# A change to a kernel

A Trainium2 kernel in raw Bass. Each change is traced through the code before it is run; then its result is given, and at the end why.

## The inputs

From the reference program:

~~~python
kernel_name = 'mk_cond_resid_d4_seqx_r8_d4e739'
~~~

The reference program's inputs, by name, type and shape:

~~~text
x: float32 [16, 128, 128]
cond_8: float32 [16, 8]
L0_cond_weight: float32 [8, 128, 128]
L0_cond_mask: float32 [128, 128]
L0_cond_bias: float32 [128]
L1_cond_skill_gate: float32 [8, 128, 512]
L1_cond_skill_up: float32 [8, 128, 512]
L1_cond_skill_down: float32 [8, 512, 128]
L1_cond_shared_gate: float32 [128, 512]
L1_cond_shared_up: float32 [128, 512]
L1_cond_shared_down: float32 [512, 128]
L2_cond_W_base: float32 [128, 128]
L2_cond_b_base: float32 [128]
L2_cond_As: float32 [8, 16, 128]
L2_cond_Bs: float32 [8, 128, 16]
L3_cond_W_up: float32 [8, 256, 128]
L3_cond_b_up: float32 [8, 256]
L3_cond_W_gate: float32 [8, 256, 128]
L3_cond_b_gate: float32 [8, 256]
L3_cond_W_down: float32 [8, 128, 256]
L3_cond_b_down: float32 [8, 128]
~~~

## The kernel

This version passes the check below. Parts that the changes do not touch are left out, as marked.

~~~python
from contextlib import ExitStack
import concourse.bass as bass
from concourse import mybir
F32 = mybir.dt.float32
F32R = mybir.dt.float32r
I32 = mybir.dt.int32
ALU = mybir.AluOpType
ACT = mybir.ActivationFunctionType
AX = mybir.AxisListType
P = 128
def cond_resid_kernel(
    nc, xT_d, cond_d, condT_d, w0_d, mask_d, bias0_d,
    sk_gate_d, sk_up_d, sk_down_d, sh_gate_d, sh_up_d, sh_down_d,
    wbase_d, bbase_d, lora_a_d, lora_b_d,
    w3_d, b3_d, outT_d,
):
    TOK = xT_d.shape[1]
    B, E = cond_d.shape
    S = TOK // B
    I = sh_gate_d.shape[1]
    NC = I // P
    H3 = w3_d.shape[2] // 3
    NC3 = H3 // P
    GT = 512
    NG = TOK // GT
    BG = GT // S
    TOPK = 2
    PG = BG * TOPK
    NP = B * TOPK
    OI = P // E
    OB = P // OI
    LORA_SCALE = 2.0
    MOE_SCALE = 1.0 / 12
    W3 = 3 * H3
    NB3 = 2 * NC3 + 1
    assert S == P and B * E == P and NG == 4 and NC == 4 and NC3 == 2 and BG == 4
    with ExitStack() as ctx:
        def sb(name, shape, dt=F32):
            return ctx.enter_context(nc.sbuf_tensor(name, shape, dt))
        def sem(name):
            return ctx.enter_context(nc.semaphore(name))
        xT = sb("xT", [P, TOK])
        x_hi = sb("x_hi", [P, TOK], F32R)
        x_lo = sb("x_lo", [P, TOK], F32R)
# ... lines 45 to 50 left out
        delta16 = sb("delta16", [P, OI])
        y_kron = sb("y_kron", [P, B, OI])
        wbotT = sb("wbotT", [P, B, P])
        ident = sb("ident", [P, P])
        biases = sb("biases", [P, 2])
        cond_bc = sb("cond_bc", [P, B, E])
        rev = sb("rev", [P, E])
        rev_i = sb("rev_i", [P, E], I32)
        r_a = sb("r_a", [P, B, E])
        r_b = sb("r_b", [P, B, E])
        r_w = sb("r_w", [P, B, E])
        r_w2 = sb("r_w2", [P, B, E])
        r_s = sb("r_s", [P, 8, B])
        pair_w0 = sb("pair_w0", [P, B, TOPK])
        pair_w1 = sb("pair_w1", [P, B, TOPK])
        pair_w = sb("pair_w", [P, B, TOPK])
        pair_e = sb("pair_e", [P, B, TOPK], I32)
        best_e = sb("best_e", [P, B], I32)
        sh_raw = sb("sh_raw", [P, 3, I])
        sh_hi = sb("sh_hi", [P, 3, I], F32R)
# ... lines 71 to 79 left out
        l2_raw = sb("l2_raw", [P, 3, P])
        l2_hi = sb("l2_hi", [P, 2, P], F32R)
        l2_lo = sb("l2_lo", [P, 2, P], F32R)
        lora_h = sb("lora_h", [P, BG, S])
        w3 = sb("w3", [P, E, W3])
        b3 = sb("b3", [P, E, NB3])
        batch_w3 = sb("batch_w3", [P, BG, W3])
# ... lines 87 to 89 left out
        gu = ctx.enter_context(nc.psum_tensor("gu", [P, 4, GT], F32))
        yy = ctx.enter_context(nc.psum_tensor("yy", [P, 4, GT], F32))
        cond_in, w0_in, mask_in, x_in = sem("cond_in"), sem("w0_in"), sem("mask_in"), sem("x_in")
        shgu_in, shdn_in, l2_in, skill_in, w3_in = (
            sem("shgu_in"), sem("shdn_in"), sem("l2_in"), sem("skill_in"), sem("w3_in"))
        out_stored = sem("out_stored")
        pool_const = sem("pool_const")
        route_step = sem("route_step")
        exp_ready, exp_in_ready, route_ready = sem("exp_ready"), sem("exp_in_ready"), sem("route_ready")
        setup_dve = sem("setup_dve")
        kron_ready, masked_ready = sem("kron_ready"), sem("masked_ready")
        wbot_done, wbot_act, wbot_dve = sem("wbot_done"), sem("wbot_act"), sem("wbot_dve")
        l0_done, x1_done, x1hi_done, x1lo_dve, x1lo_pool = (
            sem("l0_done"), sem("x1_done"), sem("x1hi_done"), sem("x1lo_dve"), sem("x1lo_pool"))
        whi_done, wlo_done = sem("whi_done"), sem("wlo_done")
# ... lines 105 to 109 left out
        ex_gelu_done, ex_prod_done, x2_done = sem("ex_gelu_done"), sem("ex_prod_done"), sem("x2_done")
        l2_hi_done, l2_lo_done, l2_h_done, l2_hs_done, l2_x_done, x3_done = (
            sem("l2_hi_done"), sem("l2_lo_done"), sem("l2_h_done"), sem("l2_hs_done"), sem("l2_x_done"), sem("x3_done"))
        w3_copied, b3_copied = sem("w3_copied"), sem("b3_copied")
        up3_done, gate3_done, dn3_done = sem("up3_done"), sem("gate3_done"), sem("dn3_done")
        silu_done, hid3_done, out_done = sem("silu_done"), sem("hid3_done"), sem("out_done")
        N_SKILL = 3 * E
        N_W3 = 2
        def cols(i, n):
            return bass.ds(i * n, n)
        pair_w_cols = pair_w[:].rearrange("p b k -> p (b k)")
        pair_e_cols = pair_e[:].rearrange("p b k -> p (b k)")
# ... lines 122 to 124 left out
        def _(sp):
            sp.dma_start(cond_rep[:], bass.AP(condT_d.tensor, 0, [[B, E], [0, OI], [1, B]])).then_inc(cond_in, 16)
            sp.dma_start(w0[:], w0_d).then_inc(w0_in, 16)
            for g in range(NG):
                sp.dma_start(xT[:, g * GT:(g + 1) * GT], xT_d[:, g * GT:(g + 1) * GT]).then_inc(x_in, 16)
            sp.dma_start(sh_raw[:, 0, :], sh_gate_d).then_inc(shgu_in, 16)
            sp.dma_start(sh_raw[:, 1, :], sh_up_d).then_inc(shgu_in, 16)
            sp.dma_start(sh_raw[:, 2, :].rearrange("p (c h) -> p c h", c=NC),
                         sh_down_d.rearrange("(c p) h -> p c h", p=P)).then_inc(shdn_in, 16)
            sp.dma_start(l2_raw[:, 0, :], wbase_d).then_inc(l2_in, 16)
            sp.dma_start(l2_raw[:, 1, :], lora_a_d).then_inc(l2_in, 16)
            sp.dma_start(l2_raw[:, 2, :], lora_b_d).then_inc(l2_in, 16)
            for e in range(E):
                sp.dma_start(sk_gu[:, e, 0:I], sk_gate_d[e]).then_inc(skill_in, 16)
                sp.dma_start(sk_gu[:, e, I:2 * I], sk_up_d[e]).then_inc(skill_in, 16)
                sp.dma_start(sk_dn[:, e, :].rearrange("p (c h) -> p c h", c=NC),
                             sk_down_d[e].rearrange("(c p) h -> p c h", p=P)).then_inc(skill_in, 16)
            sp.dma_start(w3[:], w3_d).then_inc(w3_in, 16)
            sp.dma_start(b3[:], b3_d).then_inc(w3_in, 16)
            for g in range(NG):
                sp.wait_ge(out_done, (g + 1) * BG)
                sp.dma_start(outT_d[:, g * GT:(g + 1) * GT], x3T[:, g * GT:(g + 1) * GT]).then_inc(out_stored, 16)
            sp.wait_ge(out_stored, 16 * NG)
        @block.gpsimd
        def _(pool):
            pool.memset(ident[:], 0.0).then_inc(pool_const, 1)
            pool.iota(rev_i[:], [[-1, E]], base=E, channel_multiplier=0).then_inc(pool_const, 1)
            pool.wait_ge(pool_const, 2)
            pool.affine_select(out=ident[:], in_=ident[:], compare_op=ALU.not_equal, fill=1.0, base=0,
                               pattern=[[-1, P]], channel_multiplier=1).then_inc(pool_const, 1)
            for g in range(1, NG):
                c = slice(g * GT, (g + 1) * GT)
                pool.wait_ge(x1hi_done, g + 1)
                pool.tensor_tensor(x_lo[:, c], xT[:, c], x_hi[:, c].bitcast(F32), ALU.subtract).then_inc(x1lo_pool, 1)
        @block.tensor
        def _(pe):
            def split3(out, w_hi, w_lo, m_hi, m_lo, start, stop):
                pe.matmul(out, w_hi, m_hi, start=start, stop=False)
                pe.matmul(out, w_hi, m_lo, start=False, stop=False)
                return pe.matmul(out, w_lo, m_hi, start=False, stop=stop)
            pe.wait_ge(kron_ready, 1)
            pe.wait_ge(masked_ready, 1)
            for ob in range(OB):
                pe.matmul(gu[:, ob // 2, (ob % 2) * B * OI:(ob % 2 + 1) * B * OI], w0[:, ob * P:(ob + 1) * P],
                          y_kron[:].rearrange("p b o -> p (b o)"), start=True, stop=True).then_inc(wbot_done, 1)
            pe.wait_ge(wbot_act, 2)
            pe.wait_ge(wbot_dve, 2)
# ... lines 172 to 177 left out
            def shared_up(g, c, first):
                q = g * NC + c
                tok = bass.ds(g * GT, GT)
                ch = slice(c * P, (c + 1) * P)
                if not (first and c < 2):
                    pe.wait_ge(sh_gelu_done, q - 1)
                split3(gu[:, c % 2, :], sh_hi[:, 0, ch], sh_lo[:, 0, ch], x_hi[:, tok], x_lo[:, tok],
                       True, True).then_inc(sh_g_done, 1)
                if not (first and c < 2):
                    pe.wait_ge(sh_prod_done, q - 1)
                split3(gu[:, 2 + c % 2, :], sh_hi[:, 1, ch], sh_lo[:, 1, ch], x_hi[:, tok], x_lo[:, tok],
                       True, True).then_inc(sh_u_done, 1)
            def shared_down(g, c):
                q = g * NC + c
                ch = slice(c * P, (c + 1) * P)
                pe.wait_ge(sh_hi_done, q + 1)
                pe.wait_ge(sh_lo_done, q + 1)
                out = yy[:, bass.ds(g, 1), :].rearrange("p a n -> p (a n)")
                split3(out, sh_hi[:, 2, ch], sh_lo[:, 2, ch], prod_hi[:, c % 2, :], prod_lo[:, c % 2, :],
                       c == 0, c == NC - 1).then_inc(sh_dn_done, 1)
            def shared_group(g, first):
                pe.wait_ge(x1hi_done, g + 1)
                if first:
                    pe.wait_ge(x1lo_dve, 1)
                else:
                    pe.wait_ge(x1lo_pool, g)
                for c in range(NC):
                    shared_up(g, c, first)
                    if c >= 2:
                        shared_down(g, c - 2)
                    elif not first:
                        shared_down(g - 1, c + NC - 2)
# ... lines 210 to 263 left out
            def lora_out(g):
                pe.wait_ge(l2_hs_done, g + 1)
                pe.matmul(yy[:, 3, :], l2_raw[:, 2, :], lora_h[:].rearrange("p b s -> p (b s)"),
                          start=False, stop=True).then_inc(l2_x_done, 1)
            def expert_group(g, first, l2_first=False):
                for j in range(PG):
                    b, k = g * BG + j // TOPK, j % TOPK
                    if not (first and j == 0):
                        expert_up(b, k, j, first)
                    if j >= 1:
                        jb, jk = (j - 1) // TOPK, (j - 1) % TOPK
                        expert_down(g * BG + jb, jk, jb % 2, first and jb < 2)
                    elif not first:
                        expert_down(g * BG - 1, TOPK - 1, (BG - 1) % 2, False)
                    if not first and j == 4:
                        lora_in(g - 1, l2_first)
                    if not first and j == 6:
                        lora_out(g - 1)
# ... lines 282 to 288 left out
            def up3(b, j, first):
                tok = bass.ds(b * S, S)
                pe.wait_ge(w3_copied, b + 1)
                if first and j < 2:
                    pe.wait_ge(ex_gelu_done, NP)
# ... lines 294 to 304 left out
                for c in range(NC3):
                    mm = pe.matmul(gu[:, 2 + j % 2, c * S:(c + 1) * S], batch_w3[:, j, H3 + c * P:H3 + (c + 1) * P],
                                   xT3(tok), start=True, stop=True)
                mm.then_inc(gate3_done, 1)
            def xT3(tok):
                return x3T[:, tok]
            def down3(b, j, first):
                if first and j < 2:
                    pe.wait_ge(x2_done, B - 1 + j)
                else:
                    pe.wait_ge(out_done, b - 1)
                for c in range(NC3):
                    pe.wait_ge(hid3_done, b * NC3 + c + 1)
                    mm = pe.matmul(yy[:, j % 2, 0:S], batch_w3[:, j, 2 * H3 + c * P:2 * H3 + (c + 1) * P],
                                   hid3[:, j % 2, c * S:(c + 1) * S], start=(c == 0), stop=(c == NC3 - 1))
                mm.then_inc(dn3_done, 1)
            def l3_group(g, first):
                if not first:
                    pe.wait_ge(x3_done, g + 1)
                for j in range(BG):
                    b = g * BG + j
                    up3(b, j, first)
                    if first and j == 0:
                        expert_down(B - 1, TOPK - 1, (B - 1) % 2, False)
                    elif first and j == 2:
                        down3(1, 1, True)
                        lora_in(NG - 1, False)
                    elif j >= 1:
                        down3(b - 1, j - 1, first)
                    else:
                        down3(b - 1, BG - 1, False)
                    if first and j == 3:
                        lora_out(NG - 1)
# ... lines 338 to 342 left out
        def _(act):
            act.dma_start(cond_bc[:].rearrange("p b e -> p (b e)"),
                          bass.AP(cond_d.tensor, 0, [[0, P], [1, B * E]])).then_inc(cond_in, 16)
            act.dma_start(mask[:], bass.AP(mask_d.tensor, 0, [[0, E], [OB * P, OI], [1, OB * P]])).then_inc(mask_in, 16)
            act.dma_start(biases[:, 0:1], bias0_d).then_inc(l2_in, 16)
            act.dma_start(biases[:, 1:2], bbase_d).then_inc(l2_in, 16)
            act.wait_ge(exp_in_ready, 1)
            act.activation(r_b[:], r_a[:], ACT.Exp).then_inc(exp_ready, 1)
            act.wait_ge(shgu_in, 32)
            act.activation(sh_hi[:, 0, :], sh_raw[:, 0, :], ACT.Copy).then_inc(whi_done, 1)
            act.activation(sh_hi[:, 1, :], sh_raw[:, 1, :], ACT.Copy).then_inc(whi_done, 1)
            for k in (0, 2):
                act.wait_ge(wbot_done, 2 * k + 2)
                act.activation(wbotT[:, :, 2 * k * OI:(2 * k + 2) * OI].rearrange("p b (a o) -> p a b o", a=2),
                               gu[:, k, :].rearrange("p (a b o) -> p a b o", a=2, b=B), ACT.Copy).then_inc(wbot_act, 1)
            for g in range(NG):
                c = slice(g * GT, (g + 1) * GT)
                act.wait_ge(x1_done, g + 1)
                act.activation(x_hi[:, c], xT[:, c], ACT.Copy).then_inc(x1hi_done, 1)
                if g == 0:
                    act.wait_ge(shdn_in, 16)
                    act.activation(sh_hi[:, 2, :], sh_raw[:, 2, :], ACT.Copy).then_inc(whi_done, 1)
            act.wait_ge(l2_in, 16 * 5)
            act.activation(l2_hi[:], l2_raw[:, 0:2, :], ACT.Copy).then_inc(whi_done, 1)
            def shared_gelu(q, par, first):
                act.wait_ge(sh_g_done, q + 1)
                if not first:
                    act.wait_ge(sh_prod_done, q - 1)
                act.activation(gelu_s[:, par, :], gu[:, par, :], ACT.Gelu_apprx_tanh).then_inc(sh_gelu_done, 1)
            def shared_hi(q, par, first):
                act.wait_ge(sh_prod_done, q + 1)
                if not first:
                    act.wait_ge(sh_dn_done, q - 1)
                act.activation(prod_hi[:, par, :], prod_s[:, par, :], ACT.Copy).then_inc(sh_hi_done, 1)
            def shared_group(g, first):
                for c in range(NC):
                    shared_gelu(g * NC + c, c % 2, first and c < 2)
                    if not (first and c == 0):
                        shared_hi(g * NC + c - 1, (c - 1) % 2, first and c < 3)
            shared_group(0, True)
            with act.Fori(1, NG) as g:
                shared_group(g, False)
            def copy_down(p, k, first):
                if not first:
                    act.wait_ge(ex_dn_done, p - 1)
                e = act.value_load(pair_e_cols[0:1, bass.ds(p, 1)], min_val=0, max_val=E - 1)
                act.activation(pair_dn[:, k, :], sk_dn[:, bass.ds(e, 1), :].rearrange("p a n -> p (a n)"),
                               ACT.Copy).then_inc(dn_copied, 1)
            def expert_gelu(p, k, first):
                act.wait_ge(ex_g_done, p + 1)
                if not first:
                    act.wait_ge(ex_prod_done, p - 1)
                act.activation(gelu_s[:, k, :], gu[:, k, :], ACT.Gelu_apprx_tanh).then_inc(ex_gelu_done, 1)
            def l2_split(g):
                c = bass.ds(g * GT, GT)
                act.wait_ge(x2_done, (g + 1) * BG)
                act.activation(x_hi[:, c], yT[:, c], ACT.Copy).then_inc(l2_hi_done, 1)
            def expert_group(g, first):
                for j in range(PG):
                    if not (first and j == 0):
                        expert_gelu(g * PG + j - 1, (j - 1) % TOPK, first and j < 3)
                        copy_down(g * PG + j, j % TOPK, first and j < 2)
                    if not first and j == 2:
                        l2_split(g - 1)
            act.wait_ge(route_ready, 1)
            act.wait_ge(skill_in, 16 * N_SKILL)
            copy_down(0, 0, True)
            shared_hi(NG * NC - 1, 1, False)
            expert_group(0, True)
            with act.Fori(1, NG) as g:
                expert_group(g, False)
            def copy_b3(b, j, first):
                if not first:
                    act.wait_ge(out_done, b - BG + 1)
                e = act.value_load(best_e[0:1, bass.ds(b, 1)], min_val=0, max_val=E - 1)
                act.activation(batch_b3[:, j, :], b3[:, bass.ds(e, 1), :].rearrange("p a n -> p (a n)"),
                               ACT.Copy).then_inc(b3_copied, 1)
            def silu3(b, j, first):
                act.wait_ge(up3_done, b + 1)
                act.wait_ge(b3_copied, b + 1)
                if not first:
                    act.wait_ge(hid3_done, (b - 1) * NC3)
                for c in range(NC3):
                    cs = slice(c * S, (c + 1) * S)
                    act.activation(silu_s[:, j % 2, cs], gu[:, j % 2, cs], ACT.Silu,
                                   bias=batch_b3[:, j, c:c + 1]).then_inc(silu_done, 1)
            def l3_group(g, first):
                for j in range(BG):
                    b = g * BG + j
                    copy_b3(b, j, first)
                    if not (first and j == 0):
                        silu3(b - 1, (j - 1) % BG, first and j < 3)
                    if first and j == 0:
                        l2_split(NG - 1)
            act.wait_ge(w3_in, 16 * N_W3)
            expert_gelu(NP - 1, TOPK - 1, False)
# ... lines 439 to 443 left out
        def _(dve):
            step = [0]
            def link(ins):
                step[0] += 1
                ins.then_inc(route_step, 1)
                dve.wait_ge(route_step, step[0])
            def over_e(a):
                return a.rearrange("p (b o) -> p b o", o=1).broadcast_to([P, B, E])
            def over_b(a):
                return a.rearrange("p (o e) -> p o e", o=1).broadcast_to([P, B, E])
            dve.wait_ge(pool_const, 3)
            link(dve.tensor_reduce(delta16[:], ident[:].rearrange("p (k o) -> p o k", o=OI), AX.X, ALU.add))
            link(dve.tensor_copy(rev[:], rev_i[:]))
            dve.wait_ge(cond_in, 32)
            dve.tensor_tensor(y_kron[:], cond_rep[:].rearrange("p (b o) -> p b o", o=1).broadcast_to([P, B, OI]),
                              delta16[:].rearrange("p (b o) -> p b o", b=1).broadcast_to([P, B, OI]),
                              ALU.mult).then_inc(kron_ready, 1)
            cmax, esum, rsum, best, bestr, sec, secr, topr = (r_s[:, i, :] for i in range(8))
            link(dve.tensor_reduce(cmax, cond_bc[:], AX.X, ALU.max))
            dve.tensor_tensor(r_a[:], cond_bc[:], over_e(cmax), ALU.subtract).then_inc(exp_in_ready, 1)
            dve.wait_ge(w0_in, 16)
            dve.wait_ge(mask_in, 16)
            dve.tensor_tensor(w0[:], w0[:], mask[:], ALU.mult).then_inc(masked_ready, 1)
            dve.tensor_scalar(cond_rep2[:], cond_rep[:], LORA_SCALE, None, ALU.mult).then_inc(setup_dve, 1)
            dve.wait_ge(exp_ready, 1)
            link(dve.tensor_tensor(r_w2[:], cond_bc[:], over_e(cmax), ALU.is_equal))
            link(dve.tensor_tensor(r_w2[:], r_w2[:], over_b(rev[:]), ALU.mult))
            link(dve.tensor_reduce(topr, r_w2[:], AX.X, ALU.max))
            link(dve.tensor_scalar(best_e[:], topr, -1.0, float(E), ALU.mult, ALU.add))
            link(dve.tensor_reduce(esum, r_b[:], AX.X, ALU.add))
            link(dve.reciprocal(rsum, esum))
            link(dve.tensor_tensor(r_w[:], r_b[:], over_e(rsum), ALU.mult))
            def wbot_out(k):
                dve.wait_ge(wbot_done, 2 * k + 2)
                dve.tensor_copy(wbotT[:, :, 2 * k * OI:(2 * k + 2) * OI].rearrange("p b (a o) -> p a b o", a=2),
                                gu[:, k, :].rearrange("p (a b o) -> p a b o", a=2, b=B)).then_inc(wbot_dve, 1)
            def w_lo(k, n):
                dve.wait_ge(whi_done, n)
                dve.tensor_tensor(sh_lo[:, k, :], sh_raw[:, k, :], sh_hi[:, k, :].bitcast(F32),
                                  ALU.subtract).then_inc(wlo_done, 1)
            link(dve.tensor_reduce(best, r_w[:], AX.X, ALU.max))
            link(dve.tensor_tensor(r_a[:], r_w[:], over_e(best), ALU.is_equal))
            link(dve.tensor_tensor(r_a[:], r_a[:], over_b(rev[:]), ALU.mult))
            link(dve.tensor_reduce(bestr, r_a[:], AX.X, ALU.max))
            wbot_out(1)
            w_lo(0, 1)
            w_lo(1, 2)
            wbot_out(3)
            dve.wait_ge(l2_in, 16 * 5)
            for g in range(NG):
                c = slice(g * GT, (g + 1) * GT)
                dve.wait_ge(l0_done, g + 1)
                dve.scalar_tensor_tensor(out=xT[:, c], in0=yy[:, g, :], scalar=biases[:, 0:1], in1=xT[:, c],
                                         op0=ALU.add, op1=ALU.add).then_inc(x1_done, 1)
                if g == 0:
                    dve.wait_ge(x1hi_done, 1)
                    dve.tensor_tensor(x_lo[:, c], xT[:, c], x_hi[:, c].bitcast(F32), ALU.subtract).then_inc(x1lo_dve, 1)
            w_lo(2, 3)
            def shared_prod(q, par, first):
                dve.wait_ge(sh_gelu_done, q + 1)
                dve.wait_ge(sh_u_done, q + 1)
                if not first:
                    dve.wait_ge(sh_lo_done, q - 1)
                dve.tensor_tensor(prod_s[:, par, :], gelu_s[:, par, :], gu[:, 2 + par, :],
                                  ALU.mult).then_inc(sh_prod_done, 1)
            def shared_lo(q, par, first):
                dve.wait_ge(sh_hi_done, q + 1)
                if not first:
                    dve.wait_ge(sh_dn_done, q - 1)
                dve.tensor_tensor(prod_lo[:, par, :], prod_s[:, par, :], prod_hi[:, par, :].bitcast(F32),
                                  ALU.subtract).then_inc(sh_lo_done, 1)
            def shared_y(g):
                c = bass.ds(g * GT, GT)
                dve.wait_ge(sh_dn_done, (g + 1) * NC)
                dve.tensor_tensor(yT[:, c], yy[:, bass.ds(g, 1), :].rearrange("p a n -> p (a n)"), xT[:, c],
                                  ALU.add).then_inc(sh_y_done, 1)
            def shared_group(g, first):
                for c in range(NC):
                    shared_prod(g * NC + c, c % 2, first and c < 2)
                    if not (first and c == 0):
                        shared_lo(g * NC + c - 1, (c - 1) % 2, first and c < 3)
                    if not first and c == 2:
                        shared_y(g - 1)
            shared_group(0, True)
            link(dve.tensor_tensor(r_a[:], over_b(rev[:]), over_e(bestr), ALU.is_equal))
            link(dve.scalar_tensor_tensor(out=r_w2[:], in0=r_a[:], scalar=-2.0, in1=r_w[:], op0=ALU.mult, op1=ALU.add))
            link(dve.tensor_reduce(sec, r_w2[:], AX.X, ALU.max))
            link(dve.tensor_tensor(r_a[:], r_w2[:], over_e(sec), ALU.is_equal))
            link(dve.tensor_tensor(r_a[:], r_a[:], over_b(rev[:]), ALU.mult))
            link(dve.tensor_reduce(secr, r_a[:], AX.X, ALU.max))
            link(dve.tensor_scalar(pair_e[:, :, 0], bestr, -1.0, float(E), ALU.mult, ALU.add))
            link(dve.tensor_scalar(pair_e[:, :, 1], secr, -1.0, float(E), ALU.mult, ALU.add))
            link(dve.tensor_tensor(esum, best, sec, ALU.add))
            link(dve.reciprocal(rsum, esum))
            link(dve.tensor_tensor(pair_w0[:, :, 0], best, rsum, ALU.mult))
            link(dve.tensor_tensor(pair_w0[:, :, 1], sec, rsum, ALU.mult))
            link(dve.tensor_scalar(pair_w1[:], pair_w0[:], 1.0 - MOE_SCALE, None, ALU.mult))
            dve.scalar_tensor_tensor(out=pair_w[:], in0=pair_w0[:], scalar=MOE_SCALE, in1=pair_w1[:],
                                     op0=ALU.mult, op1=ALU.add).then_inc(route_ready, 1)
            dve.wait_ge(whi_done, 4)
            dve.tensor_tensor(l2_lo[:], l2_raw[:, 0:2, :], l2_hi[:].bitcast(F32), ALU.subtract).then_inc(wlo_done, 1)
            with dve.Fori(1, NG) as g:
                shared_group(g, False)
            def copy_gu(p, k, first):
                if not first:
                    dve.wait_ge(ex_u_done, p - 1)
                e = dve.value_load(pair_e_cols[0:1, bass.ds(p, 1)], min_val=0, max_val=E - 1)
                dve.tensor_copy(pair_gu[:, k, :], sk_gu[:, bass.ds(e, 1), :].rearrange("p a n -> p (a n)")
                                ).then_inc(gu_copied, 1)
            def expert_prod(p, k, first):
                dve.wait_ge(ex_gelu_done, p + 1)
                dve.wait_ge(ex_u_done, p + 1)
                if first:
                    dve.wait_ge(sh_lo_done, NG * NC)
                else:
                    dve.wait_ge(ex_dn_done, p - 1)
                dve.scalar_tensor_tensor(out=prod_s[:, k, :], in0=gelu_s[:, k, :], scalar=pair_w_cols[:, bass.ds(p, 1)],
                                         in1=gu[:, 2 + k, :], op0=ALU.mult, op1=ALU.mult).then_inc(ex_prod_done, 1)
            def x2_out(b, ypar):
                c = bass.ds(b * S, S)
                dve.wait_ge(ex_dn_done, (b + 1) * TOPK)
                dve.tensor_tensor(yT[:, c], yy[:, ypar, 0:S], yT[:, c], ALU.add).then_inc(x2_done, 1)
            def l2_lo_part(g):
                c = bass.ds(g * GT, GT)
                dve.wait_ge(l2_hi_done, g + 1)
                dve.tensor_tensor(x_lo[:, c], yT[:, c], x_hi[:, c].bitcast(F32), ALU.subtract).then_inc(l2_lo_done, 1)
            def l2_scale(g, first):
                dve.wait_ge(l2_h_done, g + 1)
                if not first:
                    dve.wait_ge(l2_x_done, g)
                dve.tensor_tensor(lora_h[:], yy[:, 2, :].rearrange("p (b s) -> p b s", s=S),
                                  cond_rep2[:, bass.ds(g * BG, BG)].rearrange("p (b o) -> p b o", o=1)
                                  .broadcast_to([P, BG, S]), ALU.mult).then_inc(l2_hs_done, 1)
            def x3_out(g):
                c = bass.ds(g * GT, GT)
                dve.wait_ge(l2_x_done, g + 1)
                dve.scalar_tensor_tensor(out=x3T[:, c], in0=yy[:, 3, :], scalar=biases[:, 1:2], in1=yT[:, c],
                                         op0=ALU.add, op1=ALU.add).then_inc(x3_done, 1)
            def expert_group(g, first, l2_first=False):
                for j in range(PG):
                    p = g * PG + j
                    if not (first and j == 0):
                        copy_gu(p, j % TOPK, first and j < 2)
                        expert_prod(p - 1, (j - 1) % TOPK, first and j < 3)
                    if j % 2 == 1 and not (first and j == 1):
                        x2_out(g * BG + (j - 3) // 2, ((j - 3) // 2) % 2)
                    if not first:
                        if j == 2:
                            l2_lo_part(g - 1)
                        elif j == 5:
                            l2_scale(g - 1, l2_first)
                        elif j == 7:
                            x3_out(g - 1)
            dve.wait_ge(route_ready, 1)
            dve.wait_ge(skill_in, 16 * N_SKILL)
            copy_gu(0, 0, True)
            shared_lo(NG * NC - 1, 1, False)
            shared_y(NG - 1)
            dve.wait_ge(sh_y_done, NG)
            dve.wait_ge(setup_dve, 1)
            expert_group(0, True)
            expert_group(1, False, l2_first=True)
            with dve.Fori(2, NG) as g:
                expert_group(g, False)
            def copy_w3(b, j, first):
                if not first:
                    dve.wait_ge(dn3_done, b - BG + 1)
                e = dve.value_load(best_e[0:1, bass.ds(b, 1)], min_val=0, max_val=E - 1)
                dve.tensor_copy(batch_w3[:, j, :], w3[:, bass.ds(e, 1), :].rearrange("p a n -> p (a n)")
                                ).then_inc(w3_copied, 1)
            def hidden3(b, j, first):
                dve.wait_ge(gate3_done, b + 1)
                dve.wait_ge(b3_copied, b + 1)
                if not first:
                    dve.wait_ge(dn3_done, b - 1)
                for c in range(NC3):
                    cs = slice(c * S, (c + 1) * S)
                    dve.wait_ge(silu_done, b * NC3 + c + 1)
                    dve.scalar_tensor_tensor(out=hid3[:, j % 2, cs], in0=gu[:, 2 + j % 2, cs],
                                             scalar=batch_b3[:, j, NC3 + c:NC3 + c + 1], in1=silu_s[:, j % 2, cs],
                                             op0=ALU.add, op1=ALU.mult).then_inc(hid3_done, 1)
            def out3(b, j):
                c = bass.ds(b * S, S)
                dve.wait_ge(dn3_done, b + 1)
                dve.scalar_tensor_tensor(out=x3T[:, c], in0=yy[:, j % 2, 0:S], scalar=batch_b3[:, j, 2 * NC3:],
                                         in1=x3T[:, c], op0=ALU.add, op1=ALU.add).then_inc(out_done, 1)
            def l3_group(g, first):
                for j in range(BG):
                    b = g * BG + j
                    copy_w3(b, j, first)
                    if first and j == 0:
                        x2_out(B - 1, (B - 1) % 2)
                        l2_lo_part(NG - 1)
                    else:
                        hidden3(b - 1, (j - 1) % BG, first and j < 3)
                    if not (first and j < 2):
                        out3(b - 2, (j - 2) % BG)
                    if first and j == 2:
                        l2_scale(NG - 1, False)
                    if first and j == 3:
                        x3_out(NG - 1)
# ... lines 645 to 652 left out
def kernel(x, cond_8, L0_cond_weight, L0_cond_mask, L0_cond_bias, L1_cond_skill_gate, L1_cond_skill_up,
# ... lines 654 to 659 left out
    B, S, D = x.shape
    E = cond_8.shape[1]
    OI = D // E
    H3 = L3_cond_W_up.shape[1]
    def lay(a, *axes):
        a = np.asarray(a)
        return np.ascontiguousarray(a.transpose(*axes) if axes else a)
    def by_partition(b):
        b = np.asarray(b)
        return np.ascontiguousarray(b.reshape(E, -1, D).transpose(2, 0, 1))
# ... lines 670 to 692 left out
    aps = [nc.dram_tensor(n + "_dram", a.shape, mybir.dt.from_np(a.dtype), kind="ExternalInput").ap() for n, a in ins.items()]
    out = nc.dram_tensor("outT_dram", (D, B * S), F32, kind="ExternalOutput").ap()
# ... lines 695 to 699 left out
~~~

## The check

Each version is built for the chip and then run in the instruction-level simulator with its race detector on. The run must end, and the outputs must be finite and agree with the reference within bounds. A version can fail by a data race, a semaphore race, a deadlock, NaN or inf, wrong values, a read of memory that it has not written, or a refusal by the build. The simulator fills memory that was never written with NaN and refuses most reads of bytes that still belong to an earlier tile.

## Change 1, to the kernel above

~~~diff
--- before.py
+++ after.py
@@ -29,6 +29,7 @@
     NP = B * TOPK
     OI = P // E
     OB = P // OI
+    WARM = 20
     LORA_SCALE = 2.0
     MOE_SCALE = 1.0 / 12
     W3 = 3 * H3
@@ -52,6 +53,7 @@
         y_kron = sb("y_kron", [P, B, OI])
         wbotT = sb("wbotT", [P, B, P])
         ident = sb("ident", [P, P])
+        spare = sb("spare", [P, 1])
         biases = sb("biases", [P, 2])
         cond_bc = sb("cond_bc", [P, B, E])
         rev = sb("rev", [P, E])
@@ -110,7 +112,7 @@
         ex_gelu_done, ex_prod_done, x2_done = sem("ex_gelu_done"), sem("ex_prod_done"), sem("x2_done")
         l2_hi_done, l2_lo_done, l2_h_done, l2_hs_done, l2_x_done, x3_done = (
             sem("l2_hi_done"), sem("l2_lo_done"), sem("l2_h_done"), sem("l2_hs_done"), sem("l2_x_done"), sem("x3_done"))
-        w3_copied, b3_copied = sem("w3_copied"), sem("b3_copied")
+        w3_copied, dn3_copied, b3_copied = sem("w3_copied"), sem("dn3_copied"), sem("b3_copied")
         up3_done, gate3_done, dn3_done = sem("up3_done"), sem("gate3_done"), sem("dn3_done")
         silu_done, hid3_done, out_done = sem("silu_done"), sem("hid3_done"), sem("out_done")
         N_SKILL = 3 * E
@@ -162,6 +164,9 @@
                 pe.matmul(out, w_hi, m_hi, start=start, stop=False)
                 pe.matmul(out, w_hi, m_lo, start=False, stop=False)
                 return pe.matmul(out, w_lo, m_hi, start=False, stop=stop)
+            pe.wait_ge(pool_const, 3)
+            for _ in range(WARM):
+                pe.matmul(yy[:, 0, 0:P], ident[:], ident[:], start=True, stop=True)
             pe.wait_ge(kron_ready, 1)
             pe.wait_ge(masked_ready, 1)
             for ob in range(OB):
@@ -313,6 +318,7 @@
                     pe.wait_ge(x2_done, B - 1 + j)
                 else:
                     pe.wait_ge(out_done, b - 1)
+                pe.wait_ge(dn3_copied, b + 1)
                 for c in range(NC3):
                     pe.wait_ge(hid3_done, b * NC3 + c + 1)
                     mm = pe.matmul(yy[:, j % 2, 0:S], batch_w3[:, j, 2 * H3 + c * P:2 * H3 + (c + 1) * P],
@@ -348,6 +354,7 @@
             act.dma_start(biases[:, 1:2], bbase_d).then_inc(l2_in, 16)
             act.wait_ge(exp_in_ready, 1)
             act.activation(r_b[:], r_a[:], ACT.Exp).then_inc(exp_ready, 1)
+            act.activation(spare[:], r_b[:, 0, 0:1], ACT.Gelu_apprx_tanh)
             act.wait_ge(shgu_in, 32)
             act.activation(sh_hi[:, 0, :], sh_raw[:, 0, :], ACT.Copy).then_inc(whi_done, 1)
             act.activation(sh_hi[:, 1, :], sh_raw[:, 1, :], ACT.Copy).then_inc(whi_done, 1)
@@ -355,15 +362,14 @@
                 act.wait_ge(wbot_done, 2 * k + 2)
                 act.activation(wbotT[:, :, 2 * k * OI:(2 * k + 2) * OI].rearrange("p b (a o) -> p a b o", a=2),
                                gu[:, k, :].rearrange("p (a b o) -> p a b o", a=2, b=B), ACT.Copy).then_inc(wbot_act, 1)
-            for g in range(NG):
+            def x1_hi(g):
                 c = slice(g * GT, (g + 1) * GT)
                 act.wait_ge(x1_done, g + 1)
                 act.activation(x_hi[:, c], xT[:, c], ACT.Copy).then_inc(x1hi_done, 1)
-                if g == 0:
-                    act.wait_ge(shdn_in, 16)
-                    act.activation(sh_hi[:, 2, :], sh_raw[:, 2, :], ACT.Copy).then_inc(whi_done, 1)
-            act.wait_ge(l2_in, 16 * 5)
-            act.activation(l2_hi[:], l2_raw[:, 0:2, :], ACT.Copy).then_inc(whi_done, 1)
+            x1_hi(0)
+            act.wait_ge(shdn_in, 16)
+            act.activation(sh_hi[:, 2, :], sh_raw[:, 2, :], ACT.Copy).then_inc(whi_done, 1)
+            x1_hi(1)
             def shared_gelu(q, par, first):
                 act.wait_ge(sh_g_done, q + 1)
                 if not first:
@@ -379,13 +385,18 @@
                     shared_gelu(g * NC + c, c % 2, first and c < 2)
                     if not (first and c == 0):
                         shared_hi(g * NC + c - 1, (c - 1) % 2, first and c < 3)
+                    if first and 1 <= c <= 2:
+                        x1_hi(c + 1)
             shared_group(0, True)
+            act.wait_ge(l2_in, 16 * 5)
+            act.activation(l2_hi[:], l2_raw[:, 0:2, :], ACT.Copy).then_inc(whi_done, 1)
             with act.Fori(1, NG) as g:
                 shared_group(g, False)
-            def copy_down(p, k, first):
+            def pair_expert(p):
+                return act.value_load(pair_e_cols[0:1, bass.ds(p, 1)], min_val=0, max_val=E - 1)
+            def copy_down(p, k, e, first):
                 if not first:
                     act.wait_ge(ex_dn_done, p - 1)
-                e = act.value_load(pair_e_cols[0:1, bass.ds(p, 1)], min_val=0, max_val=E - 1)
                 act.activation(pair_dn[:, k, :], sk_dn[:, bass.ds(e, 1), :].rearrange("p a n -> p (a n)"),
                                ACT.Copy).then_inc(dn_copied, 1)
             def expert_gelu(p, k, first):
@@ -398,23 +409,29 @@
                 act.wait_ge(x2_done, (g + 1) * BG)
                 act.activation(x_hi[:, c], yT[:, c], ACT.Copy).then_inc(l2_hi_done, 1)
             def expert_group(g, first):
+                e = pair_expert(g * PG + first)
                 for j in range(PG):
                     if not (first and j == 0):
                         expert_gelu(g * PG + j - 1, (j - 1) % TOPK, first and j < 3)
-                        copy_down(g * PG + j, j % TOPK, first and j < 2)
+                        copy_down(g * PG + j, j % TOPK, e, first and j < 2)
+                        if j < PG - 1:
+                            e = pair_expert(g * PG + j + 1)
                     if not first and j == 2:
                         l2_split(g - 1)
             act.wait_ge(route_ready, 1)
             act.wait_ge(skill_in, 16 * N_SKILL)
-            copy_down(0, 0, True)
+            copy_down(0, 0, pair_expert(0), True)
             shared_hi(NG * NC - 1, 1, False)
             expert_group(0, True)
             with act.Fori(1, NG) as g:
                 expert_group(g, False)
-            def copy_b3(b, j, first):
+            def batch_expert(b):
+                return act.value_load(best_e[0:1, bass.ds(b, 1)], min_val=0, max_val=E - 1)
+            def copy_b3(b, j, e, first):
                 if not first:
                     act.wait_ge(out_done, b - BG + 1)
-                e = act.value_load(best_e[0:1, bass.ds(b, 1)], min_val=0, max_val=E - 1)
+                act.activation(batch_w3[:, j, 2 * H3:], w3[:, bass.ds(e, 1), 2 * H3:].rearrange("p a n -> p (a n)"),
+                               ACT.Copy).then_inc(dn3_copied, 1)
                 act.activation(batch_b3[:, j, :], b3[:, bass.ds(e, 1), :].rearrange("p a n -> p (a n)"),
                                ACT.Copy).then_inc(b3_copied, 1)
             def silu3(b, j, first):
@@ -427,11 +444,14 @@
                     act.activation(silu_s[:, j % 2, cs], gu[:, j % 2, cs], ACT.Silu,
                                    bias=batch_b3[:, j, c:c + 1]).then_inc(silu_done, 1)
             def l3_group(g, first):
+                e = batch_expert(g * BG)
                 for j in range(BG):
                     b = g * BG + j
-                    copy_b3(b, j, first)
                     if not (first and j == 0):
                         silu3(b - 1, (j - 1) % BG, first and j < 3)
+                    copy_b3(b, j, e, first)
+                    if j < BG - 1:
+                        e = batch_expert(b + 1)
                     if first and j == 0:
                         l2_split(NG - 1)
             act.wait_ge(w3_in, 16 * N_W3)
@@ -451,28 +471,57 @@
                 return a.rearrange("p (b o) -> p b o", o=1).broadcast_to([P, B, E])
             def over_b(a):
                 return a.rearrange("p (o e) -> p o e", o=1).broadcast_to([P, B, E])
+            cmax, esum, rsum, best, bestr, sec, secr, topr = (r_s[:, i, :] for i in range(8))
+            def top_expert():
+                link(dve.tensor_tensor(r_w2[:], cond_bc[:], over_e(cmax), ALU.is_equal))
+                link(dve.tensor_tensor(r_w2[:], r_w2[:], over_b(rev[:]), ALU.mult))
+                link(dve.tensor_reduce(topr, r_w2[:], AX.X, ALU.max))
+                link(dve.tensor_scalar(best_e[:], topr, -1.0, float(E), ALU.mult, ALU.add))
+            def softmax():
+                dve.wait_ge(exp_ready, 1)
+                link(dve.tensor_reduce(esum, r_b[:], AX.X, ALU.add))
+                link(dve.reciprocal(rsum, esum))
+                link(dve.tensor_tensor(r_w[:], r_b[:], over_e(rsum), ALU.mult))
+            def best_expert():
+                link(dve.tensor_reduce(best, r_w[:], AX.X, ALU.max))
+                link(dve.tensor_tensor(r_a[:], r_w[:], over_e(best), ALU.is_equal))
+                link(dve.tensor_tensor(r_a[:], r_a[:], over_b(rev[:]), ALU.mult))
+                link(dve.tensor_reduce(bestr, r_a[:], AX.X, ALU.max))
+            def second_value():
+                link(dve.tensor_tensor(r_a[:], over_b(rev[:]), over_e(bestr), ALU.is_equal))
+                link(dve.scalar_tensor_tensor(out=r_w2[:], in0=r_a[:], scalar=-2.0, in1=r_w[:],
+                                              op0=ALU.mult, op1=ALU.add))
+                link(dve.tensor_reduce(sec, r_w2[:], AX.X, ALU.max))
+            def second_expert():
+                link(dve.tensor_tensor(r_a[:], r_w2[:], over_e(sec), ALU.is_equal))
+                link(dve.tensor_tensor(r_a[:], r_a[:], over_b(rev[:]), ALU.mult))
+                link(dve.tensor_reduce(secr, r_a[:], AX.X, ALU.max))
+            def pair_tables():
+                link(dve.tensor_scalar(pair_e[:, :, 0], bestr, -1.0, float(E), ALU.mult, ALU.add))
+                link(dve.tensor_scalar(pair_e[:, :, 1], secr, -1.0, float(E), ALU.mult, ALU.add))
+                link(dve.tensor_tensor(esum, best, sec, ALU.add))
+                link(dve.reciprocal(rsum, esum))
+                link(dve.tensor_tensor(pair_w0[:, :, 0], best, rsum, ALU.mult))
+                link(dve.tensor_tensor(pair_w0[:, :, 1], sec, rsum, ALU.mult))
+                link(dve.tensor_scalar(pair_w1[:], pair_w0[:], 1.0 - MOE_SCALE, None, ALU.mult))
+                dve.scalar_tensor_tensor(out=pair_w[:], in0=pair_w0[:], scalar=MOE_SCALE, in1=pair_w1[:],
+                                         op0=ALU.mult, op1=ALU.add).then_inc(route_ready, 1)
             dve.wait_ge(pool_const, 3)
-            link(dve.tensor_reduce(delta16[:], ident[:].rearrange("p (k o) -> p o k", o=OI), AX.X, ALU.add))
-            link(dve.tensor_copy(rev[:], rev_i[:]))
+            dve.tensor_reduce(delta16[:], ident[:].rearrange("p (k o) -> p o k", o=OI), AX.X,
+                              ALU.add).then_inc(setup_dve, 1)
+            dve.wait_ge(setup_dve, 1)
             dve.wait_ge(cond_in, 32)
             dve.tensor_tensor(y_kron[:], cond_rep[:].rearrange("p (b o) -> p b o", o=1).broadcast_to([P, B, OI]),
                               delta16[:].rearrange("p (b o) -> p b o", b=1).broadcast_to([P, B, OI]),
                               ALU.mult).then_inc(kron_ready, 1)
-            cmax, esum, rsum, best, bestr, sec, secr, topr = (r_s[:, i, :] for i in range(8))
+            link(dve.tensor_copy(rev[:], rev_i[:]))
             link(dve.tensor_reduce(cmax, cond_bc[:], AX.X, ALU.max))
             dve.tensor_tensor(r_a[:], cond_bc[:], over_e(cmax), ALU.subtract).then_inc(exp_in_ready, 1)
+            top_expert()
             dve.wait_ge(w0_in, 16)
             dve.wait_ge(mask_in, 16)
             dve.tensor_tensor(w0[:], w0[:], mask[:], ALU.mult).then_inc(masked_ready, 1)
             dve.tensor_scalar(cond_rep2[:], cond_rep[:], LORA_SCALE, None, ALU.mult).then_inc(setup_dve, 1)
-            dve.wait_ge(exp_ready, 1)
-            link(dve.tensor_tensor(r_w2[:], cond_bc[:], over_e(cmax), ALU.is_equal))
-            link(dve.tensor_tensor(r_w2[:], r_w2[:], over_b(rev[:]), ALU.mult))
-            link(dve.tensor_reduce(topr, r_w2[:], AX.X, ALU.max))
-            link(dve.tensor_scalar(best_e[:], topr, -1.0, float(E), ALU.mult, ALU.add))
-            link(dve.tensor_reduce(esum, r_b[:], AX.X, ALU.add))
-            link(dve.reciprocal(rsum, esum))
-            link(dve.tensor_tensor(r_w[:], r_b[:], over_e(rsum), ALU.mult))
             def wbot_out(k):
                 dve.wait_ge(wbot_done, 2 * k + 2)
                 dve.tensor_copy(wbotT[:, :, 2 * k * OI:(2 * k + 2) * OI].rearrange("p b (a o) -> p a b o", a=2),
@@ -481,23 +530,22 @@
                 dve.wait_ge(whi_done, n)
                 dve.tensor_tensor(sh_lo[:, k, :], sh_raw[:, k, :], sh_hi[:, k, :].bitcast(F32),
                                   ALU.subtract).then_inc(wlo_done, 1)
-            link(dve.tensor_reduce(best, r_w[:], AX.X, ALU.max))
-            link(dve.tensor_tensor(r_a[:], r_w[:], over_e(best), ALU.is_equal))
-            link(dve.tensor_tensor(r_a[:], r_a[:], over_b(rev[:]), ALU.mult))
-            link(dve.tensor_reduce(bestr, r_a[:], AX.X, ALU.max))
+            softmax()
             wbot_out(1)
             w_lo(0, 1)
+            wbot_out(3)
             w_lo(1, 2)
-            wbot_out(3)
+            best_expert()
             dve.wait_ge(l2_in, 16 * 5)
-            for g in range(NG):
+            def x1_out(g):
                 c = slice(g * GT, (g + 1) * GT)
                 dve.wait_ge(l0_done, g + 1)
                 dve.scalar_tensor_tensor(out=xT[:, c], in0=yy[:, g, :], scalar=biases[:, 0:1], in1=xT[:, c],
                                          op0=ALU.add, op1=ALU.add).then_inc(x1_done, 1)
-                if g == 0:
-                    dve.wait_ge(x1hi_done, 1)
-                    dve.tensor_tensor(x_lo[:, c], xT[:, c], x_hi[:, c].bitcast(F32), ALU.subtract).then_inc(x1lo_dve, 1)
+            x1_out(0)
+            dve.wait_ge(x1hi_done, 1)
+            dve.tensor_tensor(x_lo[:, 0:GT], xT[:, 0:GT], x_hi[:, 0:GT].bitcast(F32), ALU.subtract).then_inc(x1lo_dve, 1)
+            x1_out(1)
             w_lo(2, 3)
             def shared_prod(q, par, first):
                 dve.wait_ge(sh_gelu_done, q + 1)
@@ -522,32 +570,25 @@
                     shared_prod(g * NC + c, c % 2, first and c < 2)
                     if not (first and c == 0):
                         shared_lo(g * NC + c - 1, (c - 1) % 2, first and c < 3)
+                    if first and c == 0:
+                        second_value()
+                    if first and 1 <= c <= 2:
+                        x1_out(c + 1)
+                    if first and c == 3:
+                        second_expert()
                     if not first and c == 2:
                         shared_y(g - 1)
             shared_group(0, True)
-            link(dve.tensor_tensor(r_a[:], over_b(rev[:]), over_e(bestr), ALU.is_equal))
-            link(dve.scalar_tensor_tensor(out=r_w2[:], in0=r_a[:], scalar=-2.0, in1=r_w[:], op0=ALU.mult, op1=ALU.add))
-            link(dve.tensor_reduce(sec, r_w2[:], AX.X, ALU.max))
-            link(dve.tensor_tensor(r_a[:], r_w2[:], over_e(sec), ALU.is_equal))
-            link(dve.tensor_tensor(r_a[:], r_a[:], over_b(rev[:]), ALU.mult))
-            link(dve.tensor_reduce(secr, r_a[:], AX.X, ALU.max))
-            link(dve.tensor_scalar(pair_e[:, :, 0], bestr, -1.0, float(E), ALU.mult, ALU.add))
-            link(dve.tensor_scalar(pair_e[:, :, 1], secr, -1.0, float(E), ALU.mult, ALU.add))
-            link(dve.tensor_tensor(esum, best, sec, ALU.add))
-            link(dve.reciprocal(rsum, esum))
-            link(dve.tensor_tensor(pair_w0[:, :, 0], best, rsum, ALU.mult))
-            link(dve.tensor_tensor(pair_w0[:, :, 1], sec, rsum, ALU.mult))
-            link(dve.tensor_scalar(pair_w1[:], pair_w0[:], 1.0 - MOE_SCALE, None, ALU.mult))
-            dve.scalar_tensor_tensor(out=pair_w[:], in0=pair_w0[:], scalar=MOE_SCALE, in1=pair_w1[:],
-                                     op0=ALU.mult, op1=ALU.add).then_inc(route_ready, 1)
+            pair_tables()
             dve.wait_ge(whi_done, 4)
             dve.tensor_tensor(l2_lo[:], l2_raw[:, 0:2, :], l2_hi[:].bitcast(F32), ALU.subtract).then_inc(wlo_done, 1)
             with dve.Fori(1, NG) as g:
                 shared_group(g, False)
-            def copy_gu(p, k, first):
+            def pair_expert(p):
+                return dve.value_load(pair_e_cols[0:1, bass.ds(p, 1)], min_val=0, max_val=E - 1)
+            def copy_gu(p, k, e, first):
                 if not first:
                     dve.wait_ge(ex_u_done, p - 1)
-                e = dve.value_load(pair_e_cols[0:1, bass.ds(p, 1)], min_val=0, max_val=E - 1)
                 dve.tensor_copy(pair_gu[:, k, :], sk_gu[:, bass.ds(e, 1), :].rearrange("p a n -> p (a n)")
                                 ).then_inc(gu_copied, 1)
             def expert_prod(p, k, first):
@@ -580,10 +621,15 @@
                 dve.scalar_tensor_tensor(out=x3T[:, c], in0=yy[:, 3, :], scalar=biases[:, 1:2], in1=yT[:, c],
                                          op0=ALU.add, op1=ALU.add).then_inc(x3_done, 1)
             def expert_group(g, first, l2_first=False):
+                if not first:
+                    e = pair_expert(g * PG)
                 for j in range(PG):
                     p = g * PG + j
+                    if not (first and j < 2):
+                        copy_gu(p, j % TOPK, e, False)
+                    if j < PG - 1 and not (first and j < 1):
+                        e = pair_expert(p + 1)
                     if not (first and j == 0):
-                        copy_gu(p, j % TOPK, first and j < 2)
                         expert_prod(p - 1, (j - 1) % TOPK, first and j < 3)
                     if j % 2 == 1 and not (first and j == 1):
                         x2_out(g * BG + (j - 3) // 2, ((j - 3) // 2) % 2)
@@ -596,21 +642,23 @@
                             x3_out(g - 1)
             dve.wait_ge(route_ready, 1)
             dve.wait_ge(skill_in, 16 * N_SKILL)
-            copy_gu(0, 0, True)
+            copy_gu(0, 0, pair_expert(0), True)
             shared_lo(NG * NC - 1, 1, False)
+            copy_gu(1, 1, pair_expert(1), True)
             shared_y(NG - 1)
             dve.wait_ge(sh_y_done, NG)
-            dve.wait_ge(setup_dve, 1)
+            dve.wait_ge(setup_dve, 2)
             expert_group(0, True)
             expert_group(1, False, l2_first=True)
             with dve.Fori(2, NG) as g:
                 expert_group(g, False)
-            def copy_w3(b, j, first):
-                if not first:
-                    dve.wait_ge(dn3_done, b - BG + 1)
-                e = dve.value_load(best_e[0:1, bass.ds(b, 1)], min_val=0, max_val=E - 1)
-                dve.tensor_copy(batch_w3[:, j, :], w3[:, bass.ds(e, 1), :].rearrange("p a n -> p (a n)")
-                                ).then_inc(w3_copied, 1)
+            def batch_expert(b):
+                return dve.value_load(best_e[0:1, bass.ds(b, 1)], min_val=0, max_val=E - 1)
+            def copy_w3(b, j, e, first):
+                if not first:
+                    dve.wait_ge(gate3_done, b - BG + 1)
+                dve.tensor_copy(batch_w3[:, j, 0:2 * H3], w3[:, bass.ds(e, 1), 0:2 * H3]
+                                .rearrange("p a n -> p (a n)")).then_inc(w3_copied, 1)
             def hidden3(b, j, first):
                 dve.wait_ge(gate3_done, b + 1)
                 dve.wait_ge(b3_copied, b + 1)
@@ -628,9 +676,12 @@
                 dve.scalar_tensor_tensor(out=x3T[:, c], in0=yy[:, j % 2, 0:S], scalar=batch_b3[:, j, 2 * NC3:],
                                          in1=x3T[:, c], op0=ALU.add, op1=ALU.add).then_inc(out_done, 1)
             def l3_group(g, first):
+                e = batch_expert(g * BG)
                 for j in range(BG):
                     b = g * BG + j
-                    copy_w3(b, j, first)
+                    copy_w3(b, j, e, first)
+                    if j < BG - 1:
+                        e = batch_expert(b + 1)
                     if first and j == 0:
                         x2_out(B - 1, (B - 1) % 2)
                         l2_lo_part(NG - 1)
~~~

### Trace

1. The diff, in its order.
- Names: `WARM = 20`, SBUF tensor `spare` [P, 1], semaphore `dn3_copied`.
- PE: after `pe.wait_ge(pool_const, 3)`, twenty matmuls of `ident` by `ident` into `yy[:, 0, 0:P]`, with no increment. `down3` gains `pe.wait_ge(dn3_copied, b + 1)`.
- ACT setup: a Gelu of `r_b[:, 0, 0:1]` into `spare` follows the Exp. `x1_hi(2)` and `x1_hi(3)` move into shared group 0. The `l2_hi` copy moves behind that group.
- ACT experts: the expert index is loaded ahead of `copy_down`.
- ACT layer 3: `copy_b3` also writes `batch_w3[:, j, 2 * H3:]`, increments `dn3_copied`, and comes after `silu3`.
- DVE routing: split into helpers and moved. `delta16` now increments `setup_dve`, whose final wait becomes 2.
- DVE groups: `x1_out(2)` and `x1_out(3)` move into shared group 0. `copy_gu(1)` is hoisted. `copy_w3` covers `0:2 * H3` and waits on `gate3_done`.

2. Warm-up matmuls. Who writes `ident` before they read it? Pool's memset and iota raise `pool_const` to 2, Pool waits for 2, and `affine_select` makes it 3. PE's wait for 3 therefore covers the finished matrix. The output is 128 fp32 columns, inside bank 0 of `yy`. The first other-engine reader of `yy[:, 0, :]` is `x1_out(0)`, behind `dve.wait_ge(l0_done, g + 1)`. The Trainium skill's TensorE page has matmuls complete in program order, so those increments follow the warm-ups. The l0 matmuls themselves are in lines left out, so their start flag cannot be read.

3. ACT setup. The neighbours are:
`act.activation(r_b[:], r_a[:], ACT.Exp).then_inc(exp_ready, 1)`
`act.activation(spare[:], r_b[:, 0, 0:1], ACT.Gelu_apprx_tanh)`
The first writes all of `r_b`, [128, B, E]. The second reads element [0, 0] of `r_b` in every partition. Does anything order the read behind that write? ACT has no wait between the lines. The only wait on `exp_ready` is DVE's, in `softmax()`. The preceding ACT wait, `exp_in_ready >= 1`, covers `r_a` and not the Exp's output.

4. Can ACT's queue order close it? The ACT queue is FIFO, but that is issue order. The Trainium skill, "VectorE: DVE Perf Modes", warns that a same-engine read after write is not safe without a semaphore. It reports the same staleness for a ScalarE accumulator output used as the next operation's `scale`. That measured form differs from this one, where the result is an ordinary tensor input, but the dependency is the same kind: consecutive ACT instructions through SBUF. The page also reports that AWS's compiler treats such a dependency as needing a semaphore.

5. Does `spare` never being read excuse it? It keeps the stray value out of the result, but the two accesses to `r_b` still overlap without an ordering edge. The surrounding code waits on its own engine for such cases: `link` on DVE, `pool.wait_ge(pool_const, 2)` on Pool, and `dve.wait_ge(route_ready, 1)`. This pair has no equivalent. It is an unordered write and read of the same SBUF bytes.

6. Routing scratch. ACT's Exp reads `r_a`. DVE next overwrites `r_a` in `best_expert()`, after `softmax()` has waited for `exp_ready`. The early `top_expert()` writes only `r_w2`, `topr` and `best_e`, each under `link`. In group 0, `second_value()` reads linked `bestr` and `r_w`, and `second_expert()` reads linked `r_w2` and `sec`. `delta16` is covered by `setup_dve >= 1`. `cond_rep2` makes the count 2, matching the later wait. The read of `delta16` and the read of `cond_rep2` are both closed.

7. Do the moved x1 steps form a cycle? At c=0 ACT does gelu 0 and DVE does prod 0. At c=1 ACT does gelu 1, hi 0, then `x1_hi(2)`, which waits for `x1_done >= 3`. DVE does prod 1, lo 0 (`sh_hi_done >= 1`, already issued by ACT), then `x1_out(2)`. At c=2 the same pattern gives `x1_hi(3)` at 4. PE group 0 needs only `x1hi_done >= 1`, supplied before the group. Pool takes 2, 3 and 4 in turn. `whi_done` still counts gate, up, down, `l2_hi` as 1 to 4. No cycle appears.

8. Expert look-ahead. ACT's first group starts with `pair_expert(1)`, used at j=1, then loads 2 for j=2. At j=7 no further load is made, and group 1 begins with `pair_expert(8)`. On DVE, pairs 0 and 1 are copied before the first group. At its j=1 index 2 is loaded, and at j=2 `copy_gu(2, 0, e, False)` waits for `ex_u_done >= 1`, so slot 0's earlier reader is complete. A middle trip, g=2 and j=0, loads 16 and waits for `ex_u_done >= 15`. The last, pair NP-1, uses the index loaded at j=6. The indices agree; `expert_up` is partly left out.

9. Layer 3 slots. DVE writes columns `0:2 * H3` and ACT writes `2 * H3:`, so their bytes are disjoint. For b=4, slot 0, DVE waits for `gate3_done >= 1`. Up and gate for b=0 precede that increment on PE as far as the printed lines show. ACT waits for `out_done >= 1`, and `out3(0)` itself waited for `dn3_done >= 1`, so the down weights have been read. For b = B-1 the thresholds are both B-4. `down3(b)` waits for `dn3_copied >= b + 1`. ACT's source `w3` is covered by `act.wait_ge(w3_in, 16 * N_W3)`.

10. Does placing `copy_b3` after `silu3` block anything? At b=1 ACT does `silu3(0)`, needing `up3_done >= 1` and `b3_copied >= 1`. The latter came at b=0. It then copies for b=1, whose `down3` and `hidden3` come a trip later. At b=4 it needs `out3(0)`, which DVE issues at j=2 of the first group. The chain moves forward.

11. Forecast. The moved x1 steps, the look-ahead and the split `batch_w3` copies are closed by printed waits. The Exp followed at once by a Gelu reading `r_b` has no wait, on any schedule, and comes near the start of the kernel. The race detector should report it as a read after write that nothing orders, before any value comparison matters.

Verdict before the run: it fails with a data race (chance of passing: 4 in 100).

### Result

The version failed with a data race.

~~~text
RaceCondition: Single-core race (core 0)
READ(r_b) without proper synchronization with prior op WRITE(r_b) which is Activation instruction #5, but this READ is only synchronized with Activation instructions through #0.
Prior Instruction I-1044 : ACT Activation wait:S[exp_in_ready]>=1 out=[dt.float32@r_b_set:[[128, 128], [1, 128]]] in=[dt.float32@r_a_set:[[128, 128], [1, 128]], 0, 1, 0] func=ActivationFunctionType.Exp  update:S[exp_ready]++1
Current Instruction I-1045 : ACT Activation out=[dt.float32@spare_set:[[1, 128], [1, 1]]] in=[dt.float32@r_b_set:[[128, 128], [1, 1]], 0, 1, 0] func=ActivationFunctionType.Gelu_apprx_tanh 
~~~

## Trying a fix

Step 3 of the trace found this fault. WRITE(r_b) is the Exp, I-1044, Activation instruction #5; READ(r_b) is the added Gelu into `spare`, I-1045, synchronized only through #0. It needs its own wait on `exp_ready`, which the Exp already raises to 1.

~~~diff
--- before.py
+++ after.py
@@ -355,4 +355,5 @@
             act.wait_ge(exp_in_ready, 1)
             act.activation(r_b[:], r_a[:], ACT.Exp).then_inc(exp_ready, 1)
+            act.wait_ge(exp_ready, 1)
             act.activation(spare[:], r_b[:, 0, 0:1], ACT.Gelu_apprx_tanh)
             act.wait_ge(shgu_in, 32)
~~~

The Exp's completion increment makes the new wait true, so the Gelu reads finished data. No count changes and no wait cycle arises, because the Exp is issued before the wait. No printed line writes `r_b` again, and `spare` has one writer. The remaining risk is a fault that this early race hid, in the moved `x1_hi` and routing steps, the index look-ahead or the split `batch_w3` copies, some of which rest on left-out lines. Chance of passing: 86 in 100.

The patched version passed the check.

The run confirms that the wait on `exp_ready` cures the fault and that no further fault shows in the simulator; the patched version was not run on a chip. It keeps the whole change and adds only the order of the Gelu after the Exp. The Gelu could instead stand after `act.wait_ge(shgu_in, 32)` and read a column of `sh_raw[:, 0, :]` or `sh_raw[:, 1, :]`, which that wait covers; `sh_raw[:, 2, :]` is counted by `shdn_in`. That form was not run. The forecast names its reliance on left-out lines.

## Why change 1 failed

A read of an earlier ACT result needs a wait or an explicit drain even on the same engine; the check's message applies that rule, and the Trainium skill's VectorE page agrees for a related form. Before the change the Exp's output had one printed reader, DVE, behind `dve.wait_ge(exp_ready, 1)`.

A stale read could happen on a chip, but it would reach only `spare`, which no printed line reads, so this pair would not harm the outputs.

The trace in hindsight. The forecast was right. Step 3 decided it, by finding that the wait before the Exp covers `r_a` only and that the sole printed wait on `exp_ready` is DVE's in `softmax()`; step 5 adds that the unused `spare` does not excuse the pair. Both hold. Recounted: `copy_gu(2)` waits for 1, index 16 for 15, the last layer 3 slot for B-4, `whi_done` runs 1 to 4. Steps 2, 8 and 9 lean partly on left-out lines (the l0 matmuls, `expert_up`, `up3`) and each of them says so; `expert_up` is not printed at all, only its call is, where step 8 calls it partly left out. Step 7 says that PE group 0 needs only `x1hi_done >= 1`; the printed `shared_group` also waits for `x1lo_dve >= 1`, which DVE likewise supplies before its group, so its finding of no cycle is unchanged. The patched version keeps the warm-up, the moved x1 steps, the look-ahead and the split `batch_w3` copies, so the simulator accepts them; the chip is not settled.

To carry over. When a dummy activation is added behind another on ScalarE, check what its input is: if an earlier ACT instruction writes it, a semaphore wait that covers that write, or an explicit drain of ScalarE, must stand between the two, even when the dummy's output is never read. A wait already there for another purpose serves if it covers the write.
